# A change to a kernel

A Trainium2 kernel in raw Bass. Each change is traced through the code before it is run; then its result is given, and at the end why.

## The kernel

This version passes the check below. Parts that the changes do not touch are left out, as marked.

~~~python
from contextlib import ExitStack
import numpy as np
import concourse.bass as bass
from concourse import mybir
F = mybir.dt.float32
R = mybir.dt.float32r
BF = mybir.dt.bfloat16
U32 = mybir.dt.uint32
ALU = mybir.AluOpType
ACT = mybir.ActivationFunctionType
AX = mybir.AxisListType.X
P = 128
S = 1024
D = 256
NT = S // P
CH = 512
NCH = S // CH
TC = CH // P
FF = 1024
NH = 16
DI = 512
DN = 16
NE = 16
EPS = 1e-5
NB = (2 * S + NE * (P - 1)) // P
WB = 4
CONST = {}
# ... lines 28 to 32 left out
NCONST = _at
WSTAGE = {"qkv": 1536, "o": 512, "in": 2048, "xp": 768, "dt": 512, "outw": 1024, "cen": 32, "sh": 1536}
class Line:
    def __init__(self, engine, sem):
        self.e, self.sem, self.n, self.waited = engine, sem, 0, {}
    def wait(self, *tokens):
        for t in tokens:
            if t is None:
                continue
            if isinstance(t, list):
                self.wait(*t)
                continue
            key, sem, v = t
            if self.waited.get(key, 0) < v:
                self.waited[key] = v
                self.e.wait_ge(sem, v)
    def __call__(self, fn, *tokens, inc=True):
        self.wait(*tokens)
        if not inc:
            fn(self.e)
            return None
        self.n += 1
        fn(self.e).then_inc(self.sem, 1)
        return (self.sem.name, self.sem, self.n)
    @property
    def last(self):
        return (self.sem.name, self.sem, self.n) if self.n else None
class Slots:
    def __init__(self, items):
        self.free = [(i, []) for i in items]
    def get(self):
        return self.free.pop(0)
    def put(self, item, *tokens):
        self.free.append((item, list(tokens)))
class Area:
    def __init__(self, t, n):
        self.t, self.n, self.at = t, n, 0
    def take(self, n):
        a = self.at
        self.at += n
        assert self.at <= self.n, (self.at, self.n)
        return self.t[:, a:a + n]
def build(nc, d):
    ctx = ExitStack()
    with ctx:
        def sb(name, shape, dt):
            return ctx.enter_context(nc.sbuf_tensor(name, shape, dt))
        nsem = [0]
        def sem(name):
            nsem[0] += 1
            return ctx.enter_context(nc.semaphore(name))
        PS = ctx.enter_context(nc.psum_tensor("PS", [P, 8, 512], F))
        X = sb("X", [P, NT, D], F)
        C = sb("C", [P, NCONST], F)
# ... lines 87 to 89 left out
        XN = sb("XN", [P, 2, 2, NCH, CH], R)
        HOT = sb("HOT", [P, 32], R)
        TRI = sb("TRI", [P, 2 * P], BF)
        SM = sb("SM", [P, 320], F)
        early = ExitStack()
        NRA, NFA = 22528, 17792
        RA = early.enter_context(nc.sbuf_tensor("RA", [P, NRA], R))
        FA = early.enter_context(nc.sbuf_tensor("FA", [P, NFA], F))
        GX = nc.dram_tensor("GX", [NB * P, D], F, kind="Internal").ap()
        GY = nc.dram_tensor("GY", [NB * P, D], F, kind="Internal").ap()
# ... lines 100 to 105 left out
        def cst(name):
            a, n = CONST[name]
            return C[:, a:a + n]
        ident = cst("ident")
        identb, maskS, maskT = (BC16[:, i * P:(i + 1) * P] for i in range(3))
        class Chan:
            def __init__(self, name):
                self.sem, self.n = sem(name), 0
            def __call__(self, out, in_, *tokens):
                sp.wait(*tokens)
                self.n += 16
                nc.sync.dma_start(out, in_).then_inc(self.sem, 16)
                return (self.sem.name, self.sem, self.n)
        def everyone():
            return [x.last for x in lines]
        banks = Slots([PS[:, i, :] for i in range(8)])
        def mm(out, lhsT, rhs, start, stop, *tokens, inc=False, skip=False):
            return pe(lambda e: e.matmul(out, lhsT, rhs, start=start, stop=stop, skip_group_check=skip),
                      *tokens, inc=inc)
        def group(out, pairs, *tokens, start=True, stop=True, skip=False):
            t = None
            for i, (a, b) in enumerate(pairs):
                t = mm(out, a, b, start and i == 0, stop and i == len(pairs) - 1,
                       *(tokens if i == 0 else ()), inc=i == len(pairs) - 1, skip=skip)
            return t
        def three(a, b):
            return [(a[0], b[0]), (a[1], b[0]), (a[0], b[1])]
        def tr(out, in_, *tokens, inc=True):
            return pe(lambda e: e.matmul(out, in_, ident, start=True, stop=True, is_transpose=True),
                      *tokens, inc=inc)
        def split(hi, lo, src, *tokens, on=None):
            on = on or act
            if on is act:
                t1 = act(lambda e: e.activation(hi, src, ACT.Copy), *tokens)
            else:
                t1 = on(lambda e: e.tensor_copy(hi, src), *tokens)
            t2 = dve(lambda e: e.tensor_tensor(lo, src, hi.bitcast(F), ALU.subtract), t1, *tokens)
            return [t1, t2]
# ... lines 144 to 146 left out
        t_c16 = Chan("s_b16")(b16, d["b16"])
        t_tri = dve(lambda e: e.tensor_copy(TRI[:, :], b16[:, 384:640]), t_c16)
        t_c16 = dve(lambda e: e.tensor_copy(BC16[:, :], b16[:, 0:384]), t_c16)
# ... lines 150 to 183 left out
        t_eps = pool(lambda e: e.memset(mhalf, -0.5))
        def norm(ch, tmps, st, t_in, t_xnfree, pair=False):
            tk = []
            for i in range(TC):
# ... lines 188 to 200 left out
            for i in range(TC):
                t = ch * TC + i
                tmp, fr = tmps.get()
                n = dve(lambda e: e.tensor_scalar(tmp, X[:, t, :], st[:, 24 + 2 * i:25 + 2 * i], rs[:, i:i + 1],
                                                  ALU.subtract, ALU.mult), a, *fr)
                tr(b0[:, i * P:i * P + P], tmp[:, 0:P], n, t_c, *f0, inc=False)
                p = tr(b1[:, i * P:i * P + P], tmp[:, P:2 * P], *f1)
                tmps.put(tmp, p)
            out = []
            for k, b in ((0, b0), (1, b1)):
                tt = split(XN[:, 0, k, ch, :], XN[:, 1, k, ch, :], b, p, t_xnfree)
                if not pair:
                    banks.put(b, *tt)
                out += tt
            if pair:
                banks2.put(bp, *out)
            return out, n
        def xn(k, ch, a=0, b=CH):
            return (XN[:, 0, k, ch, a:b], XN[:, 1, k, ch, a:b])
        def ffn0(t_in):
            bar = everyone()
            ra, fa = Area(RA, NRA), Area(FA, NFA)
            H = [ra.take(8 * CH).rearrange("p (f n) -> p f n", f=8) for _ in range(2)]
            t_hfree = [None] * 8
            hs = Slots([fa.take(CH) for _ in range(4)])
            tmps = Slots([fa.take(D) for _ in range(4)])
            sts = [fa.take(40) for _ in range(NCH)]
            t_out = [None] * NT
            for ln in lines:
                ln.wait(bar)
            for ch in range(NCH):
# ... lines 232 to 234 left out
                xa = X[:, ch * TC:ch * TC + TC, :]
                t_b = pool(lambda e: e.tensor_tensor(xa, xa, b2h.unsqueeze(1).broadcast_to([P, TC, D]), ALU.add),
                           t_n, t_b2h)
                accs = [banks.get() for _ in range(TC)]
                t_h = []
                def down(f):
                    for i in range(TC):
                        acc, fr = accs[i]
                        t = group(acc[:, 0:D], [(Hh[:, f, i * P:i * P + P], W2Q[:, f, :]),
                                                (Hl[:, f, i * P:i * P + P], W2Q[:, f, :])],
                                  t_h[f], t_w2q, *(fr if f == 0 else ()), start=f == 0, stop=f == 7)
                        if f == 7:
                            accs[i] = (acc, t)
                    t_hfree[f] = t
                for f in range(8):
# ... lines 250 to 262 left out
                for i in range(TC):
                    acc, t = accs[i]
                    xt = X[:, ch * TC + i, :]
                    t = dve(lambda e: e.scalar_tensor_tensor(xt, acc[:, 0:D], 0.5, xt, ALU.mult, ALU.add), t, t_b)
                    banks.put(acc, t)
                    t_out[ch * TC + i] = t
            return t_out
        def stage_of():
            return [FA[:, NFA - 3072:NFA - 1536], FA[:, NFA - 1536:NFA]]
        wst = stage_of()
        ch_w = [Chan("s_wst0"), Chan("s_wst1")]
        def attention(t_in):
            bar = everyone()
            for ln in lines:
                ln.wait(bar)
            ra, fa = Area(RA, NRA), Area(FA, NFA - 3072)
            Wq = [ra.take(1536).rearrange("p (k n) -> p k n", k=2) for _ in range(2)]
            Wo = [ra.take(512).rearrange("p (k n) -> p k n", k=2) for _ in range(2)]
            KT = ra.take(8 * S).rearrange("p (j n) -> p j n", j=8)
            QT = ra.take(8 * CH).rearrange("p (j n) -> p j n", j=8)
            Qall = ra.take(TC * 1024)
            kk = ra.take(2048)
            Ks = Slots([kk[:, 0:1024], kk[:, 1024:2048]])
            V = fa.take(8 * 512).rearrange("p (t n) -> p t n", t=8)
            PT = Slots([fa.take(1024) for _ in range(8)])
            sets = Slots([])
            set0 = (fa.take(512), fa.take(512), fa.take(512))
            raw = fa.take(512)
            sts_ = [fa.take(40) for _ in range(NCH)]
            rc = fa.take(16)
            M = fa.take(16)
            att = wst[0][:, 0:1024].rearrange("p (t n) -> p t n", t=TC)
            w1_ = wst[1]
            set1 = (w1_[:, 0:512], w1_[:, 512:1024], w1_[:, 1024:1536])
            t = ch_w[0](wst[0], d["qkv"], bar)
            t_wq = split(Wq[0].rearrange("p k n -> p (k n)"), Wq[1].rearrange("p k n -> p (k n)"), wst[0], t, on=dve)
            t = ch_w[1](wst[1][:, 0:512], d["o"], bar)
            t_wo = split(Wo[0].rearrange("p k n -> p (k n)"), Wo[1].rearrange("p k n -> p (k n)"), wst[1][:, 0:512], t, on=dve)
            t_wst = [t_wq[1], t_wo[1]]
            sets.free = [(set0, []), (set1, list(t_wst))]
            t_attfree = list(t_wst)
            pads = []
            Qv = Qall.bitcast(F).rearrange("p (t h c) -> p (t h) c", t=TC, c=64)
            pads.append(pool(lambda e: e.memset(Qv[:, :, 32:48], 0.0)))
            kv = kk.bitcast(F).rearrange("p (t h c) -> p (t h) c", t=2, c=64)
            pads.append(pool(lambda e: e.memset(kv[:, :, 32:34], -1.0)))
            pads.append(pool(lambda e: e.memset(kv[:, :, 34:48], 0.0)))
            vv = V.rearrange("p t (h c) -> p (t h) c", c=32)
            pads.append(pool(lambda e: e.memset(vv[:, :, 16:17], 1.0)))
            pads.append(pool(lambda e: e.memset(vv[:, :, 17:32], 0.0)))
            t_out = [None] * NT
            Q4 = Qall.rearrange("p (t h c) -> p t h c", t=TC, c=64)
            shared = {"raw": None, "kt": [], "qfree": None, "att": t_attfree, "qt": [None] * 4}
            def project(ch):
                qkv0, f0_ = sets.get()
                tmps = Slots([qkv0[1][:, 0:256], qkv0[1][:, 256:512], qkv0[2][:, 0:256], qkv0[2][:, 256:512]])
                tmps.free = [(x, list(f0_)) for x, _ in tmps.free]
                t_xn, t_n = norm(ch, tmps, sts_[ch], t_in, None, pair=True)
                sets.put(qkv0, *[f for _, f in tmps.free])
                xa = X[:, ch * TC:ch * TC + TC, :]
                bo = cst("bo").unsqueeze(1).broadcast_to([P, TC, D])
                t_b = pool(lambda e: e.tensor_tensor(xa, xa, bo, ALU.add), t_n, t_c)
                if ch:
                    z_ = pool(lambda e: e.memset(Qv[:, :, 32:34], 0.0), shared["qfree"])
                else:
                    z_ = pads
                t_q = []
                yield
                for i in range(TC):
                    t = ch * TC + i
                    A = [xn(k, ch, i * P, i * P + P) for k in range(2)]
                    bk, fr = banks2.get()
                    m0 = group(bk[:, 0, :], [p for k in range(2) for p in three(A[k], [w[:, k, 0:512] for w in Wq])],
                               t_xn, t_wq, *fr)
                    m1 = group(bk[:, 1, 0:256], [p for k in range(2) for p in three(A[k], [w[:, k, 512:768] for w in Wq])])
                    yield
                    st, fs = sets.get()
                    qk, t1b, t2b = st
# ... lines 341 to 344 left out
                    r2 = dve(lambda e: e.tensor_tensor(vt, bk[:, 1, 0:256].rearrange("p (h c) -> p h c", c=16), bv, ALU.add),
                             m1, pads)
                    banks2.put(bk, r1, r2)
                    cs = cst("CC")[:, t * 16:t * 16 + 16].unsqueeze(1).broadcast_to([P, 32, 16])
                    q3 = qk.rearrange("p (h c) -> p h c", c=16)
                    o3 = t1b.rearrange("p (h c) -> p h c", c=16)
                    w3 = t2b.rearrange("p (h c) -> p h c", c=16)
                    se = cst("SS")[:, t * 16:t * 16 + 8].unsqueeze(1).broadcast_to([P, 32, 8])
                    so = cst("SS")[:, t * 16 + 8:t * 16 + 16].unsqueeze(1).broadcast_to([P, 32, 8])
                    a = pool(lambda e: e.tensor_tensor(o3, q3, cs, ALU.mult), r1, *fs)
                    b = dve(lambda e: e.tensor_tensor(w3[:, :, 0:8], q3[:, :, 8:16], se, ALU.mult), r1)
                    c = dve(lambda e: e.tensor_tensor(w3[:, :, 8:16], q3[:, :, 0:8], so, ALU.mult))
                    yield
                    r = dve(lambda e: e.tensor_tensor(qk, t1b, t2b, ALU.add), a, b, c)
                    rq = qk[:, 0:256].rearrange("p (h c) -> p h c", c=16)
# ... lines 360 to 370 left out
                    t_q.append([e1, e2, e3])
                    yield
                    bk, fr = banks2.get()
                    for jj in range(8):
                        p = tr(bk[:, jj // 4, (jj % 4) * P:(jj % 4) * P + P], ks[:, jj * P:jj * P + P].bitcast(F),
                               g1, g2, g3, *fr, inc=jj == 7)
                    Ks.put(ks, p)
                    dst = KT[:, :, t * P:t * P + P]
                    src = bk.rearrange("p b (j n) -> p (b j) n", n=P)
                    if i % 2:
                        tk = act(lambda e: e.activation(dst, src, ACT.Copy), p)
                    else:
                        tk = dve(lambda e: e.tensor_copy(dst, src), p)
                    banks2.put(bk, tk)
                    shared["kt"].append(tk)
                    yield
                shared["q", ch] = [t_q, z_]
                shared["b", ch] = t_b
            def turn(ch, g, toks, free, on):
                bk, fr = banks2.get()
                for b in range(2):
                    j = 2 * g + b
                    for i in range(TC):
                        p = tr(bk[:, b, i * P:i * P + P], Qall[:, i * 1024 + j * P:i * 1024 + j * P + P].bitcast(F),
                               toks, *fr, inc=b == 1 and i == TC - 1)
                dst = QT[:, 2 * g:2 * g + 2, :]
                if on is act:
                    tk = act(lambda e: e.activation(dst, bk, ACT.Copy), p, free)
                else:
                    tk = dve(lambda e: e.tensor_copy(dst, bk), p, free)
                banks2.put(bk, tk)
                return tk, p
            def maxima(ch, g):
                tq, _ = turn(ch, g, shared["q", ch], shared["qt"][g], dve)
                yield
                M3 = M.rearrange("p (t h) -> p t h", t=TC)
                Ms = M3
                kt_ = list(shared["kt"])
                t_m = shared.get("m")
                for i in range(TC):
                    w = (ch * TC + i + 1) * P
                    for hh in range(4):
                        j, o = 2 * g + hh // 2, 64 * (hh % 2)
                        bk, fr = banks2.get()
                        flat = bk.rearrange("p b n -> p (b n)")
                        for c0 in range(0, w, 512):
                            c1 = min(w, c0 + 512)
                            mm(flat[:, c0:c1], QT[o:o + 64, j, i * P:i * P + P], KT[o:o + 64, j, c0:c1], True,
                               c1 < w, tq, kt_, *fr)
                        m = mm(flat[:, w - P:w], identb, maskS, False, True, t_c16, inc=True)
                        r = dve(lambda e: e.reduce_max(M3[:, i, hh:hh + 1], flat[:, 0:w], AX), m, t_m)
                        banks2.put(bk, r)
                        yield
                a = dve(lambda e: e.tensor_copy(Q4[:, :, 4 * g:4 * g + 4, 32], M3), r)
                b = dve(lambda e: e.tensor_tensor(Q4[:, :, 4 * g:4 * g + 4, 33], M3, Q4[:, :, 4 * g:4 * g + 4, 32].bitcast(F),
                                                  ALU.subtract), a)
                shared["m"] = b
                yield
                shared["q2", g], shared["qfree"] = turn(ch, g, [a, b], m, dve if ch == 0 else dve)
            def heads(ch, g):
                nk = ch * TC + TC
                pend = None
                acc = None
                tq2 = shared["q2", g]
                def pv(kp, slots):
                    t = None
                    for u in range(2):
                        kt = 2 * kp + u
                        c0 = max(0, (kt - ch * TC) * P)
                        for hh in range(4):
                            pt, te = slots[hh]
                            t = mm(acc[0][32 * hh:32 * hh + 32, c0:CH], V[:, kt, (4 * g + hh) * 32:(4 * g + hh) * 32 + 32],
                                   pt[:, u * 512 + c0:u * 512 + CH], kt == 0, kt == nk - 1, te, *acc[1],
                                   inc=hh == 3 and u == 1)
                    for pt, te in slots:
                        PT.put(pt, t)
                    return t
                for kp in range(nk // 2 + 1):
                    if kp < nk // 2:
                        slots = []
                        for hh in range(4):
                            j, o = 2 * g + hh // 2, 64 * (hh % 2)
                            bk, fr = banks2.get()
                            pt, fp = PT.get()
                            for u in range(2):
                                kt = 2 * kp + u
                                c0 = max(0, (kt - ch * TC) * P)
                                diag = kt >= ch * TC
                                t = mm(bk[:, u, c0:CH], KT[o:o + 64, j, kt * P:kt * P + P], QT[o:o + 64, j, c0:CH],
                                       True, not diag, tq2, *fr, inc=not diag)
                                if diag:
                                    t = mm(bk[:, u, c0:c0 + P], identb, maskT, False, True, inc=True)
                            c0 = max(0, (2 * kp - ch * TC) * P)
                            c1 = max(0, (2 * kp + 1 - ch * TC) * P)
                            p2 = pt.rearrange("p (u n) -> p u n", u=2)
                            if c0 == c1:
                                te = act(lambda e: e.activation(p2, bk, ACT.Exp, scale=0.25), t, *fp)
                            else:
                                te = act(lambda e: e.activation(p2[:, 0, c0:], bk[:, 0, c0:], ACT.Exp, scale=0.25), t, *fp)
                                te = act(lambda e: e.activation(p2[:, 1, c1:], bk[:, 1, c1:], ACT.Exp, scale=0.25), t)
                            banks2.put(bk, te)
                            slots.append((pt, te))
                            yield
                    if pend:
                        if pend[0] == 0:
                            acc = banks.get()
                        t = pv(*pend)
                        yield
                    pend = (kp, slots)
                shared["qt"][g] = t
                t = dve(lambda e: e.tensor_copy(raw, acc[0]), t, shared["raw"])
                banks.put(acc[0], t)
                yield
                bk, fr = banks.get()
                for i in range(TC):
                    p = tr(bk[:, i * P:i * P + P], raw[:, i * P:i * P + P], t, *fr, inc=i == TC - 1)
                shared["raw"] = p
                b4 = bk.rearrange("p (t h c) -> p t h c", h=4, c=32)
                r3 = rc.rearrange("p (t h) -> p t h", h=4)
                a = dve(lambda e: e.reciprocal(r3, b4[:, :, :, 16]), p, shared.get("rc"))
                o4 = att[:, :, g * 64:g * 64 + 64].rearrange("p t (h c) -> p t h c", c=16)
                a = dve(lambda e: e.tensor_tensor(o4, b4[:, :, :, 0:16], r3.unsqueeze(3).broadcast_to([P, TC, 4, 16]),
                                                  ALU.mult), a, shared["att"])
                shared["rc"] = a
                banks.put(bk, a)
            def output(ch):
                yield
                bk, fr = banks2.get()
                for i in range(TC):
                    for k in range(2):
                        p = tr(bk[:, k, i * P:i * P + P], att[:, i, k * P:k * P + P], shared["rc"], *fr,
                               inc=i == TC - 1 and k == 1)
                shared["att"] = p
                AT = [XN[:, s_, :, ch, :] for s_ in range(2)]
                tt = split(AT[0], AT[1], bk, p)
                banks2.put(bk, *tt)
                yield
                for i in range(TC):
                    bk, fr = banks.get()
                    A = [[a[:, k, i * P:i * P + P] for a in AT] for k in range(2)]
                    m = group(bk[:, 0:D], [q for k in range(2) for q in three(A[k], [w[:, k, :] for w in Wo])],
                              tt, t_wo, *fr)
                    xt = X[:, ch * TC + i, :]
                    t = dve(lambda e: e.tensor_tensor(xt, bk[:, 0:D], xt, ALU.add), m, shared["b", ch])
                    banks.put(bk, t)
                    t_out[ch * TC + i] = t
                    yield
            def chain(*gens):
                for g_ in gens:
                    yield from g_
            def weave(*gens):
                live_ = [list(x) for x in gens]
                while live_:
                    for x in list(live_):
                        for _ in range(x[1]):
                            try:
                                next(x[0])
                            except StopIteration:
                                live_.remove(x)
                                break
            weave((project(0), 1))
            weave((maxima(0, 0), 1))
            for g in range(3):
                weave((maxima(0, g + 1), 2), (heads(0, g), 1))
            weave((chain(heads(0, 3), output(0)), 1), (project(1), 2))
            weave((maxima(1, 0), 1))
# ... lines 537 to 547 left out
        def experts(t_in):
# ... lines 549 to 555 left out
            WS = [[ra.take(768) for _ in range(2)] for _ in range(2)]
            H = Slots([[ra.take(CH) for _ in range(2)] for _ in range(3)])
            st_, cen = [fa.take(40) for _ in range(NCH)], fa.take(32)
            XT = fa.take(NT * D).rearrange("p (t n) -> p t n", t=NT)
            tmps = Slots([XT[:, i, :] for i in range(NT)])
            bufs = Slots([fa.take(CH) for _ in range(4)])
            small = Area(fa.take(1100), 1100)
            xin = Slots([fa.take(WB * D) for _ in range(2)])
            yout = Slots([fa.take(WB * D) for _ in range(2)])
            xts = Slots([fa.take(2 * D) for _ in range(2)])
            hb = Slots([fa.take(2 * P) for _ in range(2)])
            sg = Slots([fa.take(2 * P) for _ in range(2)])
            hts = Slots([fa.take(2 * P) for _ in range(2)])
            yg = Slots([fa.take(D) for _ in range(4)])
            sts = [bufs.free[0][0], None]
            sts = [fa.take(768) for _ in range(2)]
            t = ch_w[0](cen, d["cen"], bar)
# ... lines 573 to 583 left out
            for ch in range(NCH):
                for i in range(TC):
                    A = [xn(k, ch, i * P, i * P + P) for k in range(2)]
# ... lines 587 to 589 left out
            def t8(n):
                return small.take(NT * n).rearrange("p (t e) -> p t e", t=NT)
# ... lines 592 to 594 left out
            i1, i2 = small.take(NT).bitcast(U32), small.take(NT).bitcast(U32)
            nblk, endb, base, one16 = (small.take(16) for _ in range(4))
            eid = small.take(32).bitcast(U32)
            cmp_ = bufs.free[0][0][:, 0:NB * 16].rearrange("p (b e) -> p b e", e=16)
            es = small.take(32)
            z = dve(lambda e: e.memset(one16, 1.0))
# ... lines 601 to 616 left out
            fin = [None] * NT
            def down(n, ch, hh, tt):
                for i in range(TC):
                    t = ch * TC + i
                    acc, f_ = accs[t // 2]
                    o = acc[:, (t % 2) * D:(t % 2) * D + D]
                    fin[t] = group(o, three([x[:, i * P:i * P + P] for x in hh], [x[:, 512:768] for x in WS[n]]), tt,
                                   *(f_ if n == 0 else ()), start=n == 0 and t % 2 == 0, stop=n == 1, skip=True)
                H.put(hh, fin[t])
            def gateup(n, ch):
                bg, fg = banks.get()
                bu, fu = banks.get()
                X2 = [xn(k, ch) for k in range(2)]
                w = WS[n]
                mg = group(bg, [q for k in range(2) for q in three([x[:, k * 256:k * 256 + P] for x in w], X2[k])],
                           t_ws[n], t_xns[ch], *fg)
                mu = group(bu, [q for k in range(2) for q in three([x[:, k * 256 + P:k * 256 + 2 * P] for x in w], X2[k])], *fu)
                s_, fs = bufs.get()
                t = act(lambda e: e.activation(s_, bg, ACT.Silu), mg, *fs)
                banks.put(bg, t)
                return n, ch, bu, mu, s_, t
            def middle(n, ch, bu, mu, s_, t):
                h, fh = bufs.get()
                t = dve(lambda e: e.scalar_tensor_tensor(h, s_, 0.1, bu, ALU.mult, ALU.mult), t, mu, *fh)
                banks.put(bu, t)
                bufs.put(s_, t)
                hh, fhh = H.get()
                tt = split(hh[0], hh[1], h, t, *fhh, on=dve)
                bufs.put(h, *tt)
                return n, ch, hh, tt
# ... lines 647 to 661 left out
            for o, s_, ii in ((o1, s1, i1), (o2, s2, i2)):
# ... lines 663 to 665 left out
                t_i.append(dve(lambda e: e.tensor_copy(ii, s_), a))
            pool.wait(t_i, t_n, t_gx if u_ == 0 else None, t_gxfree[0])
            for t in range(NT):
                for ii in (i1, i2):
# ... lines 670 to 710 left out
            def fetch(gi):
                a, b = groups[gi]
                x_, f_ = xin.get()
                t = ch_g[gi % 2](x_.rearrange("p (b n) -> p b n", n=D)[:, 0:b - a, :], gx3[:, a:b, :], t_sc, *f_)
                return x_, t
# ... lines 716 to 758 left out
            def stage3(pi, regs, h_, q):
                a, b = pairs[pi]
                bk, fr = banks.get()
                for u in range(b - a):
                    p = tr(bk[:, u * P:u * P + P], h_[:, u * P:u * P + P], q, *fr, inc=u == b - a - 1)
                hb.put(h_, p)
                ht, fh = hts.get()
                w = (b - a) * P
                t = dve(lambda e: e.tensor_copy(ht[:, 0:w], bk[:, 0:w]), p, *fh)
                banks.put(bk, t)
                return regs, ht, t
# ... lines 770 to 805 left out
            t_gxfree[0] = [gs[-1][1], gs[-2][1]]
            pool.wait(t_st)
            t_out = [None] * NT
            for t in range(NT):
                ys_ = []
                for ii in (i1, i2):
                    y_, f_ = yg.get()
                    pool.wait(*f_)
                    nc.gpsimd.indirect_dma_start(y_, None, GY, bass.IndirectOffsetOnAxis(ap=ii[:, t:t + 1], axis=0))\
                        .then_inc(s_gath[t], 16)
# ... lines 816 to 826 left out
        def mamba(t_in):
# ... lines 828 to 831 left out
            def wsplit(name, n, i):
                out = [ra.take(n) for _ in range(2)]
                tk = []
                for a in range(0, n, 1536):
                    b = min(n, a + 1536)
                    t = ch_w[i % 2](wst[i % 2][:, 0:b - a], d[name][:, a:b], bar, wst_free[i % 2])
                    tt = split(out[0][:, a:b], out[1][:, a:b], wst[i % 2][:, 0:b - a], t, on=dve)
                    wst_free[i % 2] = tt
                    tk += tt
                    i += 1
                return out, tk, i
# ... lines 843 to 849 left out
            DT = [ra.take(CH) for _ in range(2)]
# ... lines 851 to 873 left out
            for ch in range(NCH):
# ... lines 875 to 939 left out
                live = {}
                pend = []
                def spread_b(n):
                    return mm(bb, HOT[0:64, n:n + 1].broadcast_to([64, P]), BCt[0:64, :], True, True, t_bb, t_hot,
                              *live.get("b", bfree), inc=True)
                def store_b(g):
                    s_, f_ = bs.get()
                    t = act(lambda e: e.activation(s_, bb, ACT.Copy), g, *f_)
                    live["b"] = [t]
                    return s_, t
                def bring_c(n):
                    return mm(cb, HOT[0:64, 16 + n:17 + n].broadcast_to([64, P]), BCt[0:64, :], True, True,
                              *live.get("c", cfree), inc=True)
                def close():
                    n, m, h_, t3, gC = pend.pop(0)
                    c_, fc_ = shc.get()
                    t4 = dve(lambda e: e.tensor_tensor(c_, h_, cb, ALU.mult), t3, gC(), *fc_)
                    sh.put(h_, t4, live.get("s"))
                    live["c"] = [t4]
                    if m == 3 and n + 1 < DN:
                        tc[n + 1] = bring_c(n + 1)
                    yb, fy = ys[m]
                    gy[m] = mm(yb, ident, c_, n == 0, n == DN - 1, t4, *(fy if n == 0 else ()), inc=True)
                    shc.put(c_, gy[m])
                nb = store_b(spread_b(0))
                tc = {0: bring_c(0)}
                for n in range(DN):
                    Bs, t_B = nb
                    for m in range(4):
                        if m == 0 and n + 1 < DN:
                            gb = spread_b(n + 1)
                        k = 16 * m + n
                        (a_, _), fa_ = ab.get()
                        fa_ = fa_ or _
                        t1 = act(lambda e: e.activation(a_, dl[:, m, :], ACT.Exp, scale=An[:, k:k + 1]), t_dl[m], t_an, *fa_)
                        b_, fb_ = sbb.get()
                        t2 = pool(lambda e: e.tensor_tensor(b_, uu[:, m, :], Bs, ALU.mult), t_u[m], t_B, *fb_)
                        h_, fh_ = sh.get()
                        init = state[:, k:k + 1] if ch else 0.0
                        t3 = dve(lambda e: e.tensor_tensor_scan(h_, a_, b_, init, ALU.mult, ALU.add), t1, t2, t_st, *fh_)
                        ab.put((a_, _), t3)
                        sbb.put(b_, t3)
                        if len(pend) == 2:
                            close()
                        if m == 2 and n + 1 < DN:
                            nb = store_b(gb)
                        if ch + 1 < NCH:
                            live["s"] = dve(lambda e: e.tensor_copy(state[:, k:k + 1], h_[:, CH - 1:CH]), t3)
                        pend.append((n, m, h_, t3, lambda n=n: tc[n]))
                    bs.put(Bs, t2)
                while pend:
                    close()
                t_bc = pe.last
                t_st = live.get("s")
                for x in ((cb, live["c"]), (bb, live["b"])):
                    banks.put(x[0], *x[1])
                for (a_, _), f in ab.free:
                    banks.put(a_, *f)
                t_y, t_ys = [], []
# ... lines 999 to 1006 left out
                    t_y += [a] + tt
                P3 = [w.rearrange("p (k n) -> p k n", k=4) for w in Wp]
                for i in range(TC):
                    bk, fr = banks.get()
                    g = group(bk[:, 0:D], [q for k in range(4) for q in three([x[:, k, i * P:i * P + P] for x in XC2],
                                                                              [w[:, k, :] for w in P3])], t_ys, t_wp, *fr)
                    xt = X[:, ch * TC + i, :]
                    a = dve(lambda e: e.tensor_tensor(xt, bk[:, 0:D], xt, ALU.add), g)
                    banks.put(bk, a)
                    t_out[ch * TC + i] = a
                t_xc2 = g
                t_y.append(g)
            return t_out
        class Pairs:
            def get(self):
                if not self.own:
                    raise AssertionError
                return self.own.pop(0)
            def put(self, bk, *tokens):
                self.own.append((bk, list(tokens)))
        banks2 = Pairs()
        def lend():
            frs = {}
            got = [banks.get() for _ in range(8)]
            for b, f in got:
                frs[b.offset] = (b, f)
            order = sorted(frs)
            lst = [frs[o] for o in order]
            banks2.own = [(PS[:, 2 * i:2 * i + 2, :], lst[2 * i][1] + lst[2 * i + 1][1]) for i in range(3)]
            for b, f in lst[6:]:
                banks.put(b, *f)
        def unlend():
            for bk, f in banks2.own:
                banks.put(bk[:, 0, :], *f)
                banks.put(bk[:, 1, :], *f)
            banks2.own = []
        zt = FA[:, 14000:14000 + D]
        t_zero = pool(lambda e: e.memset(zt, 0.0))
        t_gx = Chan("s_gz")(GX.rearrange("(b p) d -> p b d", p=P), zt.unsqueeze(1).broadcast_to([P, NB, D]), t_zero, t_w2q)
        t = ffn0(t_x)
        for ln in lines:
            ln.wait(t_gx)
        lend()
        t = attention(t)
        unlend()
        early.close()
        NRA, NFA = 10240, 17088
        WE = sb("WE", [P, NE * 768], F)
        RA = sb("RB", [P, NRA], R)
        FA = sb("FB", [P, NFA], F)
        wst = stage_of()
        t_we = [Chan(f"s_we{i}")(WE[:, i * 3072:i * 3072 + 3072], d["wr"][:, i * 3072:i * 3072 + 3072], everyone())
                for i in range(4)]
        t = ffn0(t)
        t = experts(t)
        t = mamba(t)
        t = experts(t)
        co = Chan("s_out")
# ... lines 1065 to 1067 left out
def layout(i):
    f = np.float32
    x = np.asarray(i["L0_attn_x"])[0]
    def kt(w, k):
        return np.ascontiguousarray(w.reshape(k, P, -1).transpose(1, 0, 2))
    perm = np.array([h * 16 + c for h in range(NH) for c in list(range(0, 16, 2)) + list(range(1, 16, 2))])
# ... lines 1074 to 1080 left out
    CC = np.concatenate([cos, cos], axis=1).reshape(NT, P, 16).transpose(1, 0, 2).reshape(P, NT * 16)
    SS = np.concatenate([-sin, sin], axis=1).reshape(NT, P, 16).transpose(1, 0, 2).reshape(P, NT * 16)
# ... lines 1083 to 1086 left out
    def rows(v):
        return np.broadcast_to(np.asarray(v)[None, :], (P, len(v)))
    def cols(v, k):
        return np.asarray(v).reshape(k, P, -1).transpose(1, 0, 2).reshape(P, -1)
# ... lines 1091 to 1111 left out
    return {
        "x": np.ascontiguousarray(x.reshape(NT, P, D).transpose(1, 0, 2)),
        "cst": np.ascontiguousarray(cst.astype(f)),
        "b16": np.concatenate([np.eye(P, dtype=f), mS, mT, np.triu(np.ones((P, P), f), 1), np.ones((P, P), f)], axis=1).astype(f),
        "w1": kt(g["L0_ffn_w1"].T, 2).reshape(P, 2048), "w2": kt(g["L0_ffn_w2"].T, 8).reshape(P, 2048),
        "qkv": kt(wqkv, 2).reshape(P, 1536), "o": kt(g["L0_attn_Wo"].T, 2).reshape(P, 512),
        "in": kt(g["L1_attn_in_proj_weight"].T, 2).reshape(P, 2048), "xp": kt(xp, 4).reshape(P, 768),
        "dt": np.ascontiguousarray(g["L1_attn_dt_proj_weight"].T), "outw": kt(g["L1_attn_out_proj_weight"].T, 4).reshape(P, 1024),
        "cen": kt(g["L1_ffn_centroids"].T, 2).reshape(P, 32), "we": np.ascontiguousarray(we[0:2]), "wr": np.ascontiguousarray(we[2:].transpose(1, 0, 2).reshape(P, NE * 768)),
    }
def kernel(**inputs):
    import concourse.bacc as bacc
    from concourse.bass_utils import run_bass_kernel_spmd as run
    arrays = {f"in_{k}": v for k, v in layout(inputs).items()}
    nc = bacc.Bacc("TRN2", target_bir_lowering=False, num_devices=1)
    d = {}
    for k, v in arrays.items():
        d[k[3:]] = nc.dram_tensor(k, v.shape, mybir.dt.from_np(v.dtype), kind="ExternalInput").ap()
    d["out"] = nc.dram_tensor("out", (P, NT, D), F, kind="ExternalOutput").ap()
# ... lines 1131 to 1135 left out
~~~

## The check

Each version is built for the chip and then run in the instruction-level simulator with its race detector on. The run must end, and the outputs must be finite and agree with the reference within bounds. A version can fail by a data race, a semaphore race, a deadlock, NaN or inf, wrong values, a read of memory that it has not written, or a refusal by the build. The simulator fills memory that was never written with NaN and refuses most reads of bytes that still belong to an earlier tile.

## Change 1, to the kernel above

~~~diff
--- before.py
+++ after.py
@@ -284,13 +284,15 @@
             kk = ra.take(2048)
             Ks = Slots([kk[:, 0:1024], kk[:, 1024:2048]])
             V = fa.take(8 * 512).rearrange("p (t n) -> p t n", t=8)
-            PT = Slots([fa.take(1024) for _ in range(8)])
+            PT = Slots([fa.take(CH) for _ in range(16)])
+            LAG = 2
             sets = Slots([])
             set0 = (fa.take(512), fa.take(512), fa.take(512))
             raw = fa.take(512)
             sts_ = [fa.take(40) for _ in range(NCH)]
             rc = fa.take(16)
             M = fa.take(16)
+            Mn = fa.take(16)
             att = wst[0][:, 0:1024].rearrange("p (t n) -> p t n", t=TC)
             w1_ = wst[1]
             set1 = (w1_[:, 0:512], w1_[:, 512:1024], w1_[:, 1024:1536])
@@ -404,23 +406,53 @@
                 tq, _ = turn(ch, g, shared["q", ch], shared["qt"][g], dve)
                 yield
                 M3 = M.rearrange("p (t h) -> p t h", t=TC)
-                Ms = M3
+                N3 = Mn.rearrange("p (t h) -> p t h", t=TC)
                 kt_ = list(shared["kt"])
                 t_m = shared.get("m")
+                rs_ = []
+                if ch == 0:
+                    rs_.append(dve(lambda e: e.memset(N3[:, 0, :], -3.4e38), t_m))
+                def score(out, i, hh, c0, c1, start, stop, *toks, inc=False):
+                    j, o = 2 * g + hh // 2, 64 * (hh % 2)
+                    return mm(out, QT[o:o + 64, j, i * P:i * P + P], KT[o:o + 64, j, c0:c1], start, stop, *toks, inc=inc)
                 for i in range(TC):
-                    w = (ch * TC + i + 1) * P
-                    for hh in range(4):
-                        j, o = 2 * g + hh // 2, 64 * (hh % 2)
+                    w = (ch * TC + i) * P
+                    if i % 2 == 0:
                         bk, fr = banks2.get()
-                        flat = bk.rearrange("p b n -> p (b n)")
-                        for c0 in range(0, w, 512):
-                            c1 = min(w, c0 + 512)
-                            mm(flat[:, c0:c1], QT[o:o + 64, j, i * P:i * P + P], KT[o:o + 64, j, c0:c1], True,
-                               c1 < w, tq, kt_, *fr)
-                        m = mm(flat[:, w - P:w], identb, maskS, False, True, t_c16, inc=True)
-                        r = dve(lambda e: e.reduce_max(M3[:, i, hh:hh + 1], flat[:, 0:w], AX), m, t_m)
+                        for u in range(2):
+                            m = mm(bk[:, u, :], identb, maskS.unsqueeze(1).broadcast_to([P, 4, P]), True, False, t_c16, tq, kt_, *fr)
+                            for s_ in range(4):
+                                d0 = w + s_ // 2 * P
+                                m = score(bk[:, u, s_ * P:s_ * P + P], i + s_ // 2, 2 * (s_ % 2) + u, d0, d0 + P, False, s_ == 3,
+                                          inc=s_ == 3)
+                        bv_ = bk.rearrange("p b (s n) -> p b s n", n=P)
+                        mo_ = M[:, i * 4:i * 4 + 8].rearrange("p (s b) -> p b s", b=2)
+                        r = dve(lambda e: e.reduce_max(mo_, bv_, AX), m, t_m)
                         banks2.put(bk, r)
+                        rs_.append(r)
                         yield
+                    if not w:
+                        continue
+                    hpb = 2 if w <= 256 else 1
+                    per = 2 * hpb if w <= 512 else 1
+                    for h0 in range(0, 4, per):
+                        bk, fr = banks2.get()
+                        if per == 1:
+                            flat = bk.rearrange("p b n -> p (b n)")
+                            score(flat[:, 0:512], i, h0, 0, 512, True, True, tq, kt_, *fr)
+                            m = score(flat[:, 512:w], i, h0, 512, w, True, True, inc=True)
+                            r = dve(lambda e: e.reduce_max(N3[:, i, h0:h0 + 1], flat[:, 0:w], AX), m, t_m)
+                        else:
+                            for u in range(per):
+                                m = score(bk[:, u % 2, (u // 2) * w:(u // 2) * w + w], i, h0 + u, 0, w, True, True, tq, kt_,
+                                          *fr, inc=u == per - 1)
+                            src = bk[:, :, 0:hpb * w].rearrange("p b (h n) -> p b h n", h=hpb)
+                            dst = N3[:, i, h0:h0 + per].rearrange("p (h b) -> p b h", b=2)
+                            r = dve(lambda e: e.reduce_max(dst, src, AX), m, t_m)
+                        banks2.put(bk, r)
+                        rs_.append(r)
+                        yield
+                r = dve(lambda e: e.tensor_tensor(M, M, Mn, ALU.max), rs_)
                 a = dve(lambda e: e.tensor_copy(Q4[:, :, 4 * g:4 * g + 4, 32], M3), r)
                 b = dve(lambda e: e.tensor_tensor(Q4[:, :, 4 * g:4 * g + 4, 33], M3, Q4[:, :, 4 * g:4 * g + 4, 32].bitcast(F),
                                                   ALU.subtract), a)
@@ -429,59 +461,47 @@
                 shared["q2", g], shared["qfree"] = turn(ch, g, [a, b], m, dve if ch == 0 else dve)
             def heads(ch, g):
                 nk = ch * TC + TC
-                pend = None
+                pend = []
                 acc = None
                 tq2 = shared["q2", g]
-                def pv(kp, slots):
-                    t = None
-                    for u in range(2):
-                        kt = 2 * kp + u
-                        c0 = max(0, (kt - ch * TC) * P)
-                        for hh in range(4):
-                            pt, te = slots[hh]
-                            t = mm(acc[0][32 * hh:32 * hh + 32, c0:CH], V[:, kt, (4 * g + hh) * 32:(4 * g + hh) * 32 + 32],
-                                   pt[:, u * 512 + c0:u * 512 + CH], kt == 0, kt == nk - 1, te, *acc[1],
-                                   inc=hh == 3 and u == 1)
+                def pv(kt, slots):
+                    c0 = max(0, (kt - ch * TC) * P)
+                    for hh in range(4):
+                        pt, te = slots[hh]
+                        t = mm(acc[0][32 * hh:32 * hh + 32, c0:CH], V[:, kt, (4 * g + hh) * 32:(4 * g + hh) * 32 + 32],
+                               pt[:, c0:CH], kt == 0, kt == nk - 1, te, *acc[1], inc=hh == 3)
                     for pt, te in slots:
                         PT.put(pt, t)
                     return t
-                for kp in range(nk // 2 + 1):
-                    if kp < nk // 2:
+                for kt in range(nk + LAG):
+                    if kt < nk:
                         slots = []
+                        c0 = max(0, (kt - ch * TC) * P)
                         for hh in range(4):
                             j, o = 2 * g + hh // 2, 64 * (hh % 2)
-                            bk, fr = banks2.get()
+                            bk, fr = banksT.get()
                             pt, fp = PT.get()
-                            for u in range(2):
-                                kt = 2 * kp + u
-                                c0 = max(0, (kt - ch * TC) * P)
-                                diag = kt >= ch * TC
-                                t = mm(bk[:, u, c0:CH], KT[o:o + 64, j, kt * P:kt * P + P], QT[o:o + 64, j, c0:CH],
-                                       True, not diag, tq2, *fr, inc=not diag)
-                                if diag:
-                                    t = mm(bk[:, u, c0:c0 + P], identb, maskT, False, True, inc=True)
-                            c0 = max(0, (2 * kp - ch * TC) * P)
-                            c1 = max(0, (2 * kp + 1 - ch * TC) * P)
-                            p2 = pt.rearrange("p (u n) -> p u n", u=2)
-                            if c0 == c1:
-                                te = act(lambda e: e.activation(p2, bk, ACT.Exp, scale=0.25), t, *fp)
-                            else:
-                                te = act(lambda e: e.activation(p2[:, 0, c0:], bk[:, 0, c0:], ACT.Exp, scale=0.25), t, *fp)
-                                te = act(lambda e: e.activation(p2[:, 1, c1:], bk[:, 1, c1:], ACT.Exp, scale=0.25), t)
-                            banks2.put(bk, te)
+                            t = mm(bk[:, c0:CH], KT[o:o + 64, j, kt * P:kt * P + P], QT[o:o + 64, j, c0:CH],
+                                   True, True, tq2, *fr, inc=True)
+                            te = act(lambda e: e.activation(pt[:, c0:], bk[:, c0:], ACT.Exp, scale=0.25), t, *fp)
+                            banksT.put(bk, te)
+                            if kt >= ch * TC:
+                                dd = pt[:, c0:c0 + P]
+                                te = pool(lambda e: e.affine_select(out=dd, in_=dd, compare_op=ALU.is_ge, fill=0.0, base=0,
+                                                                    pattern=[[1, P]], channel_multiplier=-1), te)
                             slots.append((pt, te))
                             yield
-                    if pend:
-                        if pend[0] == 0:
+                        pend.append((kt, slots))
+                    if kt >= LAG:
+                        if kt == LAG:
                             acc = banks.get()
-                        t = pv(*pend)
+                        t = pv(*pend.pop(0))
                         yield
-                    pend = (kp, slots)
                 shared["qt"][g] = t
                 t = dve(lambda e: e.tensor_copy(raw, acc[0]), t, shared["raw"])
                 banks.put(acc[0], t)
                 yield
-                bk, fr = banks.get()
+                bk, fr = banksT.get()
                 for i in range(TC):
                     p = tr(bk[:, i * P:i * P + P], raw[:, i * P:i * P + P], t, *fr, inc=i == TC - 1)
                 shared["raw"] = p
@@ -492,7 +512,7 @@
                 a = dve(lambda e: e.tensor_tensor(o4, b4[:, :, :, 0:16], r3.unsqueeze(3).broadcast_to([P, TC, 4, 16]),
                                                   ALU.mult), a, shared["att"])
                 shared["rc"] = a
-                banks.put(bk, a)
+                banksT.put(bk, a)
             def output(ch):
                 yield
                 bk, fr = banks2.get()
@@ -506,13 +526,13 @@
                 banks2.put(bk, *tt)
                 yield
                 for i in range(TC):
-                    bk, fr = banks.get()
+                    bk, fr = banksT.get()
                     A = [[a[:, k, i * P:i * P + P] for a in AT] for k in range(2)]
                     m = group(bk[:, 0:D], [q for k in range(2) for q in three(A[k], [w[:, k, :] for w in Wo])],
                               tt, t_wo, *fr)
                     xt = X[:, ch * TC + i, :]
                     t = dve(lambda e: e.tensor_tensor(xt, bk[:, 0:D], xt, ALU.add), m, shared["b", ch])
-                    banks.put(bk, t)
+                    banksT.put(bk, t)
                     t_out[ch * TC + i] = t
                     yield
             def chain(*gens):
@@ -1025,6 +1045,7 @@
             def put(self, bk, *tokens):
                 self.own.append((bk, list(tokens)))
         banks2 = Pairs()
+        banksT = Slots([])
         def lend():
             frs = {}
             got = [banks.get() for _ in range(8)]
@@ -1032,14 +1053,16 @@
                 frs[b.offset] = (b, f)
             order = sorted(frs)
             lst = [frs[o] for o in order]
-            banks2.own = [(PS[:, 2 * i:2 * i + 2, :], lst[2 * i][1] + lst[2 * i + 1][1]) for i in range(3)]
-            for b, f in lst[6:]:
-                banks.put(b, *f)
+            banks2.own = [(PS[:, 2 * i:2 * i + 2, :], lst[2 * i][1] + lst[2 * i + 1][1]) for i in range(2)]
+            banksT.free = lst[4:7]
+            banks.put(lst[7][0], *lst[7][1])
         def unlend():
             for bk, f in banks2.own:
                 banks.put(bk[:, 0, :], *f)
                 banks.put(bk[:, 1, :], *f)
             banks2.own = []
+            for b, f in banksT.free:
+                banks.put(b, *f)
         zt = FA[:, 14000:14000 + D]
         t_zero = pool(lambda e: e.memset(zt, 0.0))
         t_gx = Chan("s_gz")(GX.rearrange("(b p) d -> p b d", p=P), zt.unsqueeze(1).broadcast_to([P, NB, D]), t_zero, t_w2q)
~~~

### Trace

1. Hunks in order.
- PT becomes 16 slots of 512 floats (8192 floats, as before); LAG = 2; Mn takes 16 more floats of FA.
- maxima: diagonal tiles go two query tiles at a time into a bank pair, seeded by a mask matmul; off-diagonal maxima go to Mn; M = max(M, Mn).
- heads: one key tile per trip, a single bank from banksT, the maskT matmul removed, a GpSimd affine_select on pt after Exp, pv lagging two trips.
- The raw transposes and the output projection take banks from banksT.
- lend and unlend: banks2 owns banks 0-1 and 2-3, banksT owns 4, 5, 6, banks keeps 7.

2. Space. FA use: 4096 + 8192 + 1536 + 512 + 80 + 16 + 16 + 16 = 14464 floats, against 17792 − 3072 = 14720. It fits with 256 to spare.

3. Can a Python slot list run empty? heads takes 4 PT slots per trip. At kt = 2, twelve are out before pv(0) returns four, so 16 suffice. Every banksT.get and banks2.get in the changed code is followed by its put with no yield between. In project, `bk, fr = banks2.get()` is held across one yield. Meanwhile output takes the second pair and returns it before its own yield. heads takes `acc = banks.get()` at kt == LAG and returns it before the raw transposes, and the printed weaves run one heads at a time. norm lines 188-200 and schedule lines 537-547 are left out.

4. Row tiles in the diagonal block. The head is `2 * (s_ % 2) + u`, so `o = 64 * (hh % 2)` equals 64u. Bank u receives scores from one row offset only. The Trainium skill, PSUM — Partial Sum Buffer, forbids different row tiles of one tiling mode in one bank at once; that case does not arise. The mask matmul uses all 128 rows, as the old mask matmul onto a 64-row score did, and matmuls complete in program order.

5. Accumulation bits. The mask matmul has start=True and writes all 512 columns on 128 partitions, from a bf16 rhs [128, 4, 128] with step 0. That sets every bit of the bank. The four scores have start False and add onto disjoint 128-column pieces; s_ == 3 stops. Both u = 0 and u = 1 increment, and the reduce waits on the last m.

6. Index map of the diagonal maxima. mo_ element (b, s) is M[i*4 + 2s + b]. With s = 2·(s//2) + s%2, this is tile i + s//2 and head 2(s%2) + b, which matches the score call. Keys start at d0 = w + (s//2)·128, the diagonal of that tile. i = 0 and i = 2 fill all 16 entries of M.

7. Off-diagonal trips, ch 0. i = 0: w = 0, and the memset writes N3[:, 0, :]. i = 1: w = 128, hpb 2, per 4; bank u%2, columns (u//2)·128. i = 2: w = 256, two pieces fill 512 columns. i = 3: w = 384, per 2, two trips. Head h0+u has parity u%2, so each bank again has one row offset. dst (b, h) maps to 2h + b = u. A second start=True in one bank clears bits, not data, and nothing accumulates afterwards.

8. Off-diagonal trips, ch 1. i = 0: w = 512, per 2. i = 1..3: w = 640, 768, 896, per 1, split at column 512 across the two banks. Every Mn entry is written before `tensor_tensor(M, M, Mn, ALU.max)`, which waits on rs_.

9. Reuse of M and Mn. The memset and all reduces wait on t_m = b of the previous group. b waited on a, and a waited on the max op, so the last reads of both buffers are covered. The second turn waits on m, the last score matmul, before overwriting QT. Its transposes wait on a and b.

10. Ordering of pt. Exp waits on t and fp. affine_select waits on the Exp token and is in place in SBUF, which GpSimd may access. pv waits on the pool token, and PT.put carries the last pv matmul's token. The bank returns with the Exp token, taken before te is rebound. Each affine_select touches a different slot and the same partitions it reads, so no cross-core read exists. The predicate is column − partition ≥ 0, that is query ≥ key, the causal side.

11. Removed block. The maskT matmul carried no waits of its own. The old full-tile Exp read is replaced by `bk[:, c0:]`, exactly the columns written. In pv, kt = 0 has c0 = 0 in both chunks, so the start matmul covers 512 columns in each quadrant.

12. What the removal changes numerically. Before, maskT was added in PSUM ahead of Exp, so non-causal entries went to zero. Now Exp sees the unmasked diagonal block. The K pad columns 32:34 hold −1.0 and Q columns 32:33 hold M, so the argument is 0.25·(s − M). M is the causal maximum, because maskS is still applied in maxima. For key > query, s − M can be positive. For the first query of the sequence M is its own single score.

13. Does that overflow? Exp in fp32 passes the largest finite value near argument 88.7, so s − M must exceed about 355. Scores are 16-term dot products of projections of normalised rows. Their size depends on Wq and Wk, which the printed inputs do not give. The surrounding code carries hi/lo splits of q, k and M, and computes an exact maximum rather than skipping it. That effort points to scores of large magnitude. If weights are of unit scale over D = 256, q and k entries are near 16 and scores have a spread near 16·16·4 = 1024. Then many non-causal entries exceed 355 and Exp writes inf into pt.

14. Follow the inf. affine_select replaces those entries with 0.0 by selection, not multiplication, so the inf does not reach pv or the output. It does exist in SBUF between Exp and affine_select, as the output of an activation and the input of the select, which counts as inf on the way. With weights scaled by 1/√D the scores would be near 4 in spread and nothing would overflow.

15. unlend returns banks 0-3 and the three banksT entries with their tokens; bank 7 is already in banks, giving eight.

16. Weighing. Synchronisation, slots, bank use and indices all close on printed lines. The one open fault is the unmasked Exp of step 12: non-causal scores minus a causal maximum, with no bound in the code. It occurs on every schedule if the scores are large, first at heads(0, 0), kt = 0. A refusal of the broadcast rhs or the accumulation group is a smaller risk. The forecast is an inf on the way, with a pass as the close alternative if the weights are small.

Verdict before the run: it produces NaN or inf (chance of passing: 42 in 100).

### Result

The version passed the check.

## Why change 1 passed

A near version failed with a data race:

~~~text
PsumBankConflict: PSUM bank conflict (core 0): PE WRITE(PS) and the earlier PE WRITE(PS) both use PSUM bank 0, partitions 0-31, and nothing orders them: the earlier instruction is PE instruction #308 and engine PE is only synchronized with PE instructions through #306. PSUM collision: two Tensor Engine matmuls from different row tiles (stationary operands at SBUF partitions 0 and 64, tiling mode 64x128) write the same PSUM bank quadrant (partitions 0-127 and 0-127) without ordering. The PE array runs different row tiles of one tiling mode concurrently; on trn2 this is NRT error 1004 (PSUM_COLLISION) at 4 or more fp32 columns per matmul and silently wrong sums at 1-2 columns.
[cut]
~~~

From that version to this one:

~~~diff
--- before.py
+++ after.py
@@ -421,10 +421,12 @@
                         bk, fr = banks2.get()
                         for u in range(2):
-                            d0 = w + u * P
                             m = mm(bk[:, u, :], identb, maskS.unsqueeze(1).broadcast_to([P, 4, P]), True, False, t_c16, tq, kt_, *fr)
-                            for hh in range(4):
-                                m = score(bk[:, u, hh * P:hh * P + P], i + u, hh, d0, d0 + P, False, hh == 3, inc=hh == 3)
-                        bv_ = bk.rearrange("p b (h n) -> p (b h) n", n=P)
-                        r = dve(lambda e: e.reduce_max(M[:, i * 4:i * 4 + 8], bv_, AX), m, t_m)
+                            for s_ in range(4):
+                                d0 = w + s_ // 2 * P
+                                m = score(bk[:, u, s_ * P:s_ * P + P], i + s_ // 2, 2 * (s_ % 2) + u, d0, d0 + P, False, s_ == 3,
+                                          inc=s_ == 3)
+                        bv_ = bk.rearrange("p b (s n) -> p b s n", n=P)
+                        mo_ = M[:, i * 4:i * 4 + 8].rearrange("p (s b) -> p b s", b=2)
+                        r = dve(lambda e: e.reduce_max(mo_, bv_, AX), m, t_m)
                         banks2.put(bk, r)
                         rs_.append(r)
@@ -443,8 +445,8 @@
                         else:
                             for u in range(per):
-                                m = score(bk[:, u // hpb, (u % hpb) * w:(u % hpb) * w + w], i, h0 + u, 0, w, True, True, tq, kt_,
+                                m = score(bk[:, u % 2, (u // 2) * w:(u // 2) * w + w], i, h0 + u, 0, w, True, True, tq, kt_,
                                           *fr, inc=u == per - 1)
                             src = bk[:, :, 0:hpb * w].rearrange("p b (h n) -> p b h n", h=hpb)
-                            dst = N3[:, i, h0:h0 + per].rearrange("p (b h) -> p b h", b=2)
+                            dst = N3[:, i, h0:h0 + per].rearrange("p (h b) -> p b h", b=2)
                             r = dve(lambda e: e.reduce_max(dst, src, AX), m, t_m)
                         banks2.put(bk, r)
~~~

The tightest place is the packing of four heads into one bank pair in `maxima`. `score` takes its operands at `o = 64 * (hh % 2)`, so even heads use the row tile at partition 0 and odd heads the one at 64. The deciding rule comes from the Trainium skill, PSUM — Partial Sum Buffer, and the message repeats it: different row tiles of one tiling mode must not write one bank quadrant without ordering, and queue order does not give it.

The near version wrote `score(bk[:, u, hh * P:hh * P + P], i + u, hh, ...)` for hh 0 to 3, so offsets 0 and 64 followed each other into one bank with no wait. That matches "partitions 0 and 64" and bank 0. At ch 0, i 0 it is the first such pair in program order. `bk[:, u // hpb, ...]` had the same fault for hpb = 2.

Here the head is `2 * (s_ % 2) + u` in bank u, and `h0 + u` in bank `u % 2` with h0 even: one offset per bank. The rearranges of `mo_` and `dst` restore head order. The original kernel was protected by one head per bank pair, handed on through the reduce token. A chip run: not run.

The trace in hindsight. Steps 4 to 7 closed the real risk correctly; the forecast came from steps 13 and 14. "That effort points to scores of large magnitude" infers input size from coding style, and "If weights are of unit scale" was assumed, not checked. The threshold (88.7 / 0.25, about 355) is right, but no printed line puts s − M above it, and step 14 gave the opposite case equally. Step 14 also showed that `fill=0.0` keeps such entries out of pv, and its "counts as inf on the way" was asserted. With every printed place closed and the only fault conditional on unprinted values, the forecast should have been a pass with this as residual risk. That exposure remains in the passing version for larger scores: not run.

To carry over. When several matmuls with a 64-row contraction and one tiling mode are packed into one PSUM bank quadrant, list each one's operand start partition per bank and check that it is the same or that a wait or an explicit drain separates them. An overflow that depends on unprinted input sizes is a residual risk, not a finding.
